# A change to a kernel

A Trainium2 kernel in raw Bass. Each change is traced through the code before it is run; then its result is given, and at the end why.

## The inputs

From the reference program:

~~~python
kernel_name = 'mk_decoder_preln_d1_seqx_r4_e2fa70'
~~~

The reference program's inputs, by name, type and shape:

~~~text
x: float32 [32, 128, 512]
ctx_512: float32 [32, 128, 128]
L0_attn_Wr: float32 [512, 512]
L0_attn_br: float32 [512]
L0_attn_Wk: float32 [512, 512]
L0_attn_bk: float32 [512]
L0_attn_Wv: float32 [512, 512]
L0_attn_bv: float32 [512]
L0_attn_Wg: float32 [512, 512]
L0_attn_bg: float32 [512]
L0_attn_Wo: float32 [512, 512]
L0_attn_bo: float32 [512]
L0_attn_ln_g: float32 [512]
L0_attn_ln_b: float32 [512]
L0_attn_maa_k: float32 [512]
L0_attn_maa_v: float32 [512]
L0_attn_maa_r: float32 [512]
L0_attn_maa_g: float32 [512]
L0_attn_time_decay: float32 [32]
L0_attn_time_faaaa: float32 [32]
L0_ffn_ln_w: float32 [512]
L0_ffn_ln_b: float32 [512]
L0_ffn_W1: float32 [2048, 512]
L0_ffn_b1: float32 [2048]
L0_ffn_W2: float32 [512, 2048]
L0_ffn_b2: float32 [512]
~~~

## The kernel

This version passes the check below. Parts that the changes do not touch are left out, as marked.

~~~python
from contextlib import ExitStack
import numpy as np
import concourse.bass as bass
# ... lines 4 to 10 stand in the diff
ACT = mybir.ActivationFunctionType
AX_X = mybir.AxisListType.X
P = 128
NSEQ = 32
T = 128
C = 512
KT = C // P
H = 32
D = C // H
NKV = 8
GQ = H // NKV
FF = 4 * C
FT = FF // P
# ... lines 24 to 26 left out
PIECES = 16
BLK = 32
EPS = 1e-5
# ... lines 30 to 39 stand in the diff
COLUMNS = ("bv", "bk", "br", "bg", "ln_g", "ln_b", "maa_v", "maa_k", "maa_r", "maa_g")
ROWS = ("bo", "ffn_ln_w", "ffn_ln_b", "b2")
def build(nc, x, ctx_in, weights, w12, columns, rows, heads, b1, masks_in, out):
    with ExitStack() as ctx:
        def sb(name, shape, dtype=F32):
            return ctx.enter_context(nc.sbuf_tensor(name, shape, dtype))
        named = {}
        def sem(name):
            if name not in named:
                named[name] = ctx.enter_context(nc.semaphore(name))
            return named[name]
        rt = ctx.enter_context(nc.psum_tensor("rt", [P, 4 * 512], F32))
        bank_a, bank_b, bank_o, bank_y = (ctx.enter_context(nc.psum_tensor(f"bank_{k}", [P, 512], F32)) for k in "aboy")
        def rtb(g):
            return rt[:, g * 512:(g + 1) * 512]
        wt = {k: sb(f"w_{k}", [P, KT, C]) for k in R_WEIGHTS}
        w1q = sb("w1q", [P, FT, KT, P], BF16)
        w2q = sb("w2q", [P, FT, C], BF16)
# ... lines 58 to 63 left out
        row = {k: sb(f"r_{k}", [P, C]) for k in ROWS}
        bv_row = sb("bv_row", [P, C])
# ... lines 66 to 72 left out
        b1row = sb("b1row", [P, FF])
        xin = [sb(f"xin{i}", [P, C]) for i in range(3)]
# ... lines 75 to 77 left out
        rstd = {k: sb(f"rstd_{k}", [P, 1]) for k in "qxfg"}
# ... lines 79 to 92 left out
        x1 = [sb(f"x1_{i}", [P, C]) for i in range(2)]
# ... lines 94 to 105 left out
        rden = sb("rden", [P, H])
# ... lines 107 to 125 stand in the diff
        atts = [att[:, :, :, :, :],
# ... lines 127 to 136 stand in the diff
            return ap.bitcast(U16).rearrange("p (b two) -> p b two", two=2)[:, :, 1]
        def squares_of(ap):
            return ap.rearrange("p g m k t -> p (g m) k t")
        def by_kind(ap):
            return ap.rearrange("p (k t) -> p k t", k=3).unsqueeze(1).to_broadcast([P, 8, 3, HALF])
        def by_head(ap, i):
            return ap[:, 24 * i:24 * i + 24].rearrange("p (q k) -> p q k", k=3).unsqueeze(3).to_broadcast([P, 8, 3, HALF])
        def per_col(ap):
            return ap.unsqueeze(2).to_broadcast([P, KT, T])
        block = ctx.enter_context(nc.Block())
        @block.sync
        def _(e):
            once = {"masks": (masks[:, :], masks_in), "columns": (all_columns[:, :, :], columns),
                    "heads": (per_head[:, :], heads), "Wv": (wv_rows, weights["Wv"]), "b1": (b1row[:, :], b1)}
            for k in R_WEIGHTS[1:]:
                once[k] = (wt[k][:, :, :], weights[k])
            def load(name):
                dst, src = once[name]
                e.dma_start(dst, src).then_inc(sem(f"sp_{name}"), 16)
            def load_row(k):
# ... lines 157 to 164 stand in the diff
                load_x(n)
# ... lines 166 to 190 left out
            def sums_gathered(n, i, src):
                if n:
                    e.wait_ge(sem("pe_dT"), n)
                e.dma_start(oden[D * i:D * i + D, :], src[D:P:32, :, :].rearrange("g j t -> g (j t)")).then_inc(sem(f"sp_oden{i}"), 16)
# ... lines 195 to 208 left out
            def w12_turned(n):
                e.wait_ge(sem("dve_w_q"), n + 1)
                k, half = n // 2 % 4, n % 2
                if n < 8:
                    dst = w1q[:, 4 * k + 2 * half:4 * k + 2 * half + 2, :, :].rearrange("p m k n -> p (m k) n")
                else:
                    dst = w2q[:, 8 * half:8 * half + 8, k * P:(k + 1) * P]
                e.dma_start(dst, wq[n % 2], transpose=True).then_inc(sem(f"sp_wT{n % 2}"), 16)
            def hidden_turned(n):
# ... lines 218 to 221 left out
                e.dma_start(hqT[:, :, :], h_bf, transpose=True).then_inc(sem("sp_hqT"), 16)
            def gelu_turned(n, i):
# ... lines 224 to 230 stand in the diff
                e.dma_start(out[n], x2[n % 3][:, :]).then_inc(sem(f"sp_out{n % 3}"), 16)
# ... lines 232 to 252 left out
            load_row("ffn_ln_b")
# ... lines 254 to 258 left out
            load("b1")
# ... lines 260 to 262 left out
            load_row("b2")
# ... lines 264 to 633 left out
        def _(e):
# ... lines 635 to 639 left out
            def centre_values():
# ... lines 641 to 643 left out
                for f in range(KT):
                    for c in range(KT):
                        at = f * C + c * P
                        e.matmul(rtb(c)[:, f * P:(f + 1) * P], wv_rows[:, at:at + P], centre[:, :], start=True, stop=True)
                    done = e.matmul(bank_y[:, f * P:(f + 1) * P], col["bv"][:, f:f + 1].to_broadcast([P, P]), centre[:, :],
# ... lines 649 to 658 left out
            def project(name, n, bank, mixed_by):
# ... lines 660 to 662 left out
                for m in range(KT):
                    for c in range(KT):
                        done = e.matmul(bank[:, m * T:(m + 1) * T], wt[f"W{name}"][:, c, m * P:(m + 1) * P],
# ... lines 666 to 683 left out
            def values_r(n, i):
# ... lines 685 to 689 left out
                for mm in range(2):
                    m = 2 * i + mm
                    for g in range(4):
                        done = e.matmul(bank_y[32 * g:32 * g + 32, m * T:m * T + HALF], vp[:, 4 * m + g, :],
                                        atts[i][:, g, mm, 0, :], start=True, stop=True)
                    for a in range(2):
                        for g in range(4):
                            at = a * H * D + 2 * D * (4 * m + g)
                            done = e.matmul(bank_y[32 * g:32 * g + 32, m * T + HALF:(m + 1) * T], vz[:, at:at + 2 * D],
# ... lines 699 to 752 left out
            def up(n, j, bank):
                e.wait_ge(sem("sp_hqT"), 16 * (n + 1))
                if n == 0:
                    for k in (2 * j, 2 * j + 1):
                        e.wait_ge(sem(f"sp_wT{k % 2}"), turned(k))
# ... lines 758 to 761 left out
            def down(n, i):
                e.wait_ge(sem(f"sp_gqT{i}"), 16 * (n + 1))
                if n == 0:
                    e.wait_ge(sem(f"sp_wT{i}"), turned(14 + i))
# ... lines 766 to 1803 left out
        def _(e):
            def norm_stats(name, src):
                e.bn_stats(stats[name][:, :], src).then_inc(sem(f"dve_mv_{name}"), 1)
            def norm_mv(name, n):
# ... lines 1808 to 1812 left out
                if name != "g":
                    e.wait_ge(sem(f"dve_mv_{name}"), 3 * n + 2)
                    e.tensor_scalar(shift[name][:, 0:1], mv[name][:, 0:1], -1.0, None,
                                    ALU.mult).then_inc(sem(f"dve_mv_{name}"), 1)
# ... lines 1817 to 1822 left out
            def stats_f(n):
                e.wait_ge(sem("pool_x2"), n + 1)
                norm_stats("f", x2[n % 3][:, :])
            def stats_g(n):
                e.wait_ge(sem("act_a"), n + 1)
                norm_stats("g", a_bf[n % 2][:, :])
            def differences(n):
                e.wait_ge(sem("act_xT"), n + 1)
                e.tensor_tensor(xx[:, :, :], xT[:, :, 0:T], xT[:, :, 1:T + 1], ALU.subtract).then_inc(sem("dve_xx"), 1)
            def mixed(n, name):
# ... lines 1833 to 1835 left out
                for c in range(KT):
                    done = e.scalar_tensor_tensor(mix[name][:, c, :], xx[:, c, :], col[f"maa_{name}"][:, c:c + 1],
                                                  xT[:, c, 1:T + 1], ALU.mult, ALU.add)
                done.then_inc(sem(f"dve_mix{name}"), 1)
            def spread_v(n):
# ... lines 1841 to 1847 left out
                e.tensor_tensor(
                    vz[:, :].rearrange("p (b n) -> p b n", b=2)[:, :, 0:H * D].rearrange("p b (a c) -> p a b c", c=2 * D)[:, :, :, 0:D],
                    bank_a[:, :].rearrange("p (a b d) -> p a b d", b=2, d=D),
                    bv_row[:, :].rearrange("p (a b d) -> p a b d", b=2, d=D), ALU.add).then_inc(sem("dve_vz"), 1)
            def decayed(n, i):
# ... lines 1853 to 1857 left out
                e.tensor_tensor(atts[i].rearrange("p g m k t -> p g (m k t)"),
                                rt[:, :].rearrange("p (g n) -> p g n", g=4)[:, :, 0:6 * HALF],
                                wm[:, i, :, :, :, :].rearrange("p g m k t -> p g (m k t)"), ALU.mult).then_inc(sem(f"dve_Ra{i}"), 1)
            def gate(n):
                e.wait_ge(sem("act_gt"), n + 1)
                e.wait_ge(sem("act_gh"), n + 1)
                e.scalar_tensor_tensor(gt[:, :, :], gt[:, :, :], 1.0, gh[:, :, :], ALU.add,
                                       ALU.mult).then_inc(sem("dve_gate"), 1)
            def scaled_y(n):
                e.wait_ge(sem("pool_rsG"), n + 1)
                e.tensor_tensor(yT[:, :, :], heads4(bank_y[:, :]), gt[:, :, :], ALU.mult).then_inc(sem("dve_yz"), 1)
            def gated_y(n):
                e.wait_ge(sem("dve_yz"), n + 1)
                e.tensor_tensor(yT[:, :, :], yT[:, :, :], gh[:, :, :], ALU.add).then_inc(sem("dve_yT"), 1)
            def first_sum(n):
# ... lines 1873 to 1876 left out
                e.tensor_tensor(x1[n % 2][:, :], bank_y[:, :], xin[n % 3][:, :], ALU.add).then_inc(sem("dve_x1"), 1)
            def maxima(n, i):
# ... lines 1879 to 1881 left out
                e.tensor_reduce(negm[:, 0:H].rearrange("p (g a j) -> p g j a", g=4, a=2)[:, :, 2 * i:2 * i + 2, :],
                                rt[:, :].rearrange("p (g j a s) -> p g j a s", g=4, j=2, a=2), AX_X, ALU.max,
# ... lines 1884 to 1890 left out
            def normalise_o(n):
# ... lines 1892 to 1895 left out
                e.tensor_tensor(x2[n % 3][:, :].rearrange("p (h j d) -> p h j d", h=NKV, d=D),
                                bank_o[:, :].rearrange("p (j h d) -> p h j d", j=GQ, d=D),
                                rden[:, :].rearrange("p (h j) -> p h j", j=GQ).unsqueeze(3).to_broadcast([P, NKV, GQ, D]),
                                ALU.mult).then_inc(sem("dve_nm"), 1)
            def weighted(n):
                e.wait_ge(sem("dve_mv_g"), 2 * n + 2)
                if n == 0:
                    e.wait_ge(sem("sp_rows"), 16 * 4)
                    e.wait_ge(sem("sp_wT1"), turned(15))
                e.scalar_tensor_tensor(hw[:, :], a_bf[n % 2][:, :], mv["g"][:, 0:1], row["ffn_ln_w"][:, :],
                                       ALU.subtract, ALU.mult).then_inc(sem("dve_hchain"), 1)
            def hidden(n):
                e.wait_ge(sem("dve_hchain"), 6 * n + 1)
                e.wait_ge(sem("act_rs_g"), 2 * n + 2)
                if n:
# ... lines 1911 to 1944 stand in the diff
                if j >= 2:
                    e.wait_ge(sem(f"act_ge{j - 2}"), n + 1)
                elif n:
# ... lines 1948 to 1996 stand in the diff
                e.tensor_tensor(squares_of(wm[:, i, :, :, :, :]), by_kind(minus_dist), by_head(rate, i), ALU.mult).then_inc(sem(f"dve_distance{i}"), 1)
            def bonus_added(i):
                e.wait_ge(sem(f"act_wm{i}"), 1)
                e.wait_ge(sem("pool_diagonal"), i + 1)
                half = wm[:, i, :, :, :, :].rearrange("p g m k t -> p (g m k t)")
                e.tensor_tensor(half, half, att[:, :, :, :, :].rearrange("p g m k t -> p (g m k t)"), ALU.add).then_inc(sem("dve_wm"), 1)
            def halves():
                e.wait_ge(sem("sp_columns"), 16)
                e.wait_ge(sem("sp_masks"), 16)
                e.tensor_scalar(half_bg[:, :], col["bg"], 0.5, None, ALU.mult)
                e.tensor_scalar(half_ln[:, 0, :], col["ln_g"], 0.5, None, ALU.mult)
                e.tensor_scalar(half_ln[:, 1, :], col["ln_b"], 0.5, None, ALU.mult).then_inc(sem("dve_columns"), 1)
# ... lines 2009 to 2108 left out
            hidden(0)
# ... lines 2110 to 2115 stand in the diff
            norm_mv("q", 4)
# ... lines 2117 to 2144 left out
            hidden_pow2(1)
# ... lines 2146 to 2151 stand in the diff
            gelu_pow2(0, 1)
# ... lines 2153 to 2190 left out
            hidden_max(2)
# ... lines 2192 to 2197 stand in the diff
            stats_x(4)
# ... lines 2199 to 2232 left out
            hidden_pow2(3)
# ... lines 2234 to 2239 stand in the diff
            gelu_round(2, 1)
# ... lines 2241 to 2274 left out
            hidden_pow2(4)
# ... lines 2276 to 2281 stand in the diff
            norm_mv("q", 8)
# ... lines 2283 to 2315 left out
            hidden(5)
# ... lines 2317 to 2322 stand in the diff
            spread_v(8)
# ... lines 2324 to 2358 left out
            hidden(6)
# ... lines 2360 to 2365 stand in the diff
            gelu_round(5, 1)
# ... lines 2367 to 2399 left out
            hidden(7)
# ... lines 2401 to 2406 stand in the diff
            gelu_quantised(6, 0)
# ... lines 2408 to 2443 left out
            hidden(8)
# ... lines 2445 to 2450 stand in the diff
            spread_v(11)
# ... lines 2452 to 2486 left out
            hidden_max(9)
# ... lines 2488 to 2493 stand in the diff
            gelu_pow2(8, 1)
# ... lines 2495 to 2529 left out
            hidden(10)
# ... lines 2531 to 2536 stand in the diff
            scaled_y(12)
# ... lines 2538 to 2572 left out
            hidden_max(11)
# ... lines 2574 to 2579 stand in the diff
            scaled_y(13)
# ... lines 2581 to 2615 left out
            hidden(12)
# ... lines 2617 to 2622 stand in the diff
            spread_v(15)
# ... lines 2624 to 2658 left out
            mixed(16, "v")
# ... lines 2660 to 2665 stand in the diff
            scaled_y(15)
# ... lines 2667 to 2701 left out
            hidden(14)
# ... lines 2703 to 2708 stand in the diff
            spread_v(17)
# ... lines 2710 to 2744 left out
            hidden(15)
# ... lines 2746 to 2751 stand in the diff
            gated_y(17)
# ... lines 2753 to 2788 left out
# ... lines 2789 to 2794 stand in the diff
# ... lines 2795 to 2831 left out
# ... lines 2832 to 2837 stand in the diff
# ... lines 2838 to 2874 left out
# ... lines 2875 to 2880 stand in the diff
# ... lines 2881 to 2917 left out
# ... lines 2918 to 2923 stand in the diff
# ... lines 2924 to 2960 left out
# ... lines 2961 to 2966 stand in the diff
# ... lines 2967 to 3004 left out
# ... lines 3005 to 3010 stand in the diff
# ... lines 3011 to 3046 left out
# ... lines 3047 to 3052 stand in the diff
# ... lines 3053 to 3086 left out
            hidden(23)
# ... lines 3088 to 3093 stand in the diff
            gelu_quantised(22, 0)
# ... lines 3095 to 3133 left out
            hidden(24)
# ... lines 3135 to 3140 stand in the diff
            first_sum(26)
# ... lines 3142 to 3181 left out
            hidden_max(25)
# ... lines 3183 to 3188 stand in the diff
            gelu_quantised(24, 1)
# ... lines 3190 to 3221 left out
            hidden_pow2(26)
# ... lines 3223 to 3228 stand in the diff
            gelu_round(25, 1)
# ... lines 3230 to 3264 left out
            gelu_max(26, 1)
# ... lines 3266 to 3271 stand in the diff
            norm_mv("q", 31)
# ... lines 3273 to 3308 left out
            hidden_pow2(28)
# ... lines 3310 to 3315 stand in the diff
            stats_x(30)
# ... lines 3317 to 3345 left out
            scaled_y(31)
# ... lines 3347 to 3352 stand in the diff
            norm_mv("x", 31)
# ... lines 3354 to 3378 left out
            hidden(30)
# ... lines 3380 to 3385 stand in the diff
            up_out(30, 0, bank_a)
# ... lines 3387 to 3398 left out
            hidden(31)
# ... lines 3400 to 3405 stand in the diff
            gelu_quantised(30, 0)
# ... lines 3407 to 3426 left out
        def _(e):
# ... lines 3428 to 3434 left out
            def rstd_exp(name, n):
                per = 2 if name == "g" else 3
                e.wait_ge(sem(f"act_rs_{name}"), per * n + 1)
                e.activation(rstd[name][:, :], logv[name][:, :], ACT.Exp, scale=-0.5).then_inc(sem(f"act_rs_{name}"), 1)
                if name != "g":
                    e.wait_ge(sem(f"dve_mv_{name}"), 3 * n + 3)
                    e.wait_ge(sem(f"act_rs_{name}"), 3 * n + 2)
                    e.activation(shift[name][:, 1:2], shift[name][:, 0:1], ACT.Copy,
                                 scale=rstd[name][:, 0:1]).then_inc(sem(f"act_rs_{name}"), 1)
            def normalise_q(n):
# ... lines 3445 to 3448 left out
                e.activation(xn, xin[n % 3][:, :], ACT.Identity, bias=shift["q"][:, 1:2],
                             scale=rstd["q"][:, 0:1]).then_inc(sem("act_xn"), 1)
            def normalise_x(n):
# ... lines 3452 to 3454 left out
                e.activation(xq[:, :, :].rearrange("p j (h d) -> p j h d", d=D),
                             x1[n % 2][:, :].rearrange("p (h j d) -> p j h d", j=GQ, d=D), ACT.Identity,
                             bias=shift["x"][:, 1:2], scale=rstd["x"][:, 0:1]).then_inc(sem("act_xq"), 1)
            def normalise_f(n):
                e.wait_ge(sem("act_rs_f"), 3 * n + 3)
                if n >= 2:
                    e.wait_ge(sem("dve_res"), n - 1)
                e.activation(a_bf[n % 2][:, :], x2[n % 3][:, :], ACT.Identity, bias=shift["f"][:, 1:2],
                             scale=rstd["f"][:, 0:1]).then_inc(sem("act_a"), 1)
# ... lines 3464 to 3471 left out
            def x_turned(n):
# ... lines 3473 to 3476 left out
                e.activation(xT[:, :, 1:T + 1], heads4(bank_o[:, :]), ACT.Copy).then_inc(sem("act_xT"), 1)
# ... lines 3478 to 3486 left out
            def gate_tanh(n):
# ... lines 3488 to 3490 left out
                for m in range(KT):
                    done = e.activation(gt[:, m, :], bank_b[:, m * T:(m + 1) * T], ACT.Tanh,
                                        bias=half_bg[:, m:m + 1], scale=0.5)
# ... lines 3494 to 3502 left out
            def squares(n):
# ... lines 3504 to 3506 left out
                e.activation(yT[:, :, :], heads4(bank_y[:, :]), ACT.Square).then_inc(sem("act_sq"), 1)
# ... lines 3508 to 3511 left out
            def head_rstd(n):
                e.wait_ge(sem("act_expv"), 2 * n + 1)
                e.activation(yT[:, :, :], yT[:, :, :], ACT.Exp, scale=-0.5).then_inc(sem("act_expv"), 1)
            def queries_x(n):
# ... lines 3516 to 3520 left out
                e.activation(qdense[:, :, :], heads4(rtb(0)), ACT.Copy).then_inc(sem("act_qdense"), 1)
            def maxima_turned(n):
# ... lines 3523 to 3525 left out
                e.activation(negT[:, :], bank_o[0:H, 0:T], ACT.Copy).then_inc(sem("act_neg"), 1)
            def weights_x(n, i):
# ... lines 3528 to 3532 left out
                e.activation(pT[:, :, :].rearrange("p g n -> p (g n)"), rt[:, :], ACT.Exp,
                             scale=float(D) ** -0.5).then_inc(sem(f"act_ex{i}"), 1)
            def out_even(n):
# ... lines 3536 to 3540 left out
                e.activation(odense[:, :, :], heads4(bank_o[:, :]), ACT.Copy).then_inc(sem("act_oT0"), 1)
            def out_odd(n):
# ... lines 3543 to 3546 left out
                e.activation(oT[:, :, :], heads4(bank_o[:, :]), ACT.Copy).then_inc(sem("act_oT1"), 1)
            def values_copied(n):
# ... lines 3549 to 3552 left out
                e.activation(vp[0:HALF, :, :], vz[0:HALF, 0:H * D].rearrange("p (q c) -> p q c", q=PAIRS),
                             ACT.Copy).then_inc(sem("act_vp"), 1)
            def gelu(n, j):
                e.wait_ge(sem(f"dve_ze{j}"), n + 1)
# ... lines 3557 to 3571 stand in the diff
                e.activation(bv_row[:, :], bank_y[:, :], ACT.Copy).then_inc(sem("act_Wv"), 1)
# ... lines 3573 to 4743 left out
        def _(e):
            def mixed(n, name):
# ... lines 4746 to 4748 left out
                for c in range(KT):
                    done = e.tensor_scalar(mix[name][:, c, :], xx[:, c, :], col[f"maa_{name}"][:, c:c + 1], 1.0,
                                           ALU.mult, ALU.mult)
                done.then_inc(sem(f"pool_part{name}"), 1)
                e.wait_ge(sem(f"pool_part{name}"), n + 1)
                e.tensor_tensor(mix[name][:, :, :], mix[name][:, :, :], xT[:, :, 1:T + 1],
                                ALU.add).then_inc(sem(f"pool_mix{name}"), 1)
            def by_parity(n):
# ... lines 4757 to 4762 left out
                e.tensor_scalar(rz[:, :, 0:2, :], rT[:, :, :].rearrange("p k (e t) -> p k e t", e=2), parity[:, 0:1], 1.0,
                                ALU.mult, ALU.mult)
                e.tensor_scalar(rz[:, :, 2, :], rT[:, :, HALF:T], parity[:, 1:2], 1.0, ALU.mult, ALU.mult)
                e.tensor_scalar(rz[:, :, 3, :], rT[:, :, 0:HALF], parity[:, 1:2], 1.0, ALU.mult,
                                ALU.mult).then_inc(sem("pool_rz"), 1)
            def with_bias(n):
# ... lines 4769 to 4772 left out
                e.tensor_tensor(xin[n % 3][:, :], xin[n % 3][:, :], row["bo"][:, :], ALU.add).then_inc(sem("pool_xb"), 1)
            def gate_parts(n):
                e.wait_ge(sem("dve_gate"), n + 1)
                e.tensor_tensor(gh[:, :, :], gt[:, :, :], per_col(half_ln[:, 1, :]), ALU.mult).then_inc(sem("pool_G2"), 1)
                e.wait_ge(sem("pool_G2"), n + 1)
                e.tensor_tensor(gt[:, :, :], gt[:, :, :], per_col(half_ln[:, 0, :]), ALU.mult).then_inc(sem("pool_G1"), 1)
            def gate_rstd(n):
                e.wait_ge(sem("act_expv"), 2 * n + 2)
                e.wait_ge(sem("pool_G1"), n + 1)
                e.tensor_tensor(gt[:, :, :], gt[:, :, :], yT[:, :, :], ALU.mult).then_inc(sem("pool_rsG"), 1)
            def second_sum(n):
# ... lines 4784 to 4800 stand in the diff
                else:
                    e.wait_ge(sem("sp_masks"), 16)
                    e.wait_ge(sem("sp_heads"), 16)
                e.tensor_tensor(squares_of(att[:, :, :, :, :]), by_kind(on_diagonal), by_head(bonus, i), ALU.mult).then_inc(sem("pool_diagonal"), 1)
            def zeros():
                e.memset(vz[:, :], 0.0)
                e.memset(xT[:, :, 0:1], 0.0)
# ... lines 4808 to 4813 stand in the diff
                e.wait_ge(sem("dve_columns"), 1)
# ... lines 4815 to 4850 left out
# ... lines 4851 to 4856 stand in the diff
# ... lines 4857 to 5153 left out
def constants():
    s, t = np.arange(P)[:, None], np.arange(T)[None, :]
    head = np.arange(P) // D
    distance = np.where(s < t, s + 1 - t, -NEVER)
    kinds = [np.concatenate([distance[:HALF, :HALF]] * 2)] + [distance[:, HALF:]] * 2
    diagonals = [np.concatenate([np.eye(HALF)] * 2)] + [np.eye(P)[:, HALF:]] * 2
    return np.concatenate([
        np.eye(P),
        (head[:, None] == head[None, :]) / D,
        np.eye(P) - (head[:, None] == head[None, :]) / D,
        *kinds, *diagonals,
        head[:, None] % 2 == np.arange(2),
    ], 1).astype(np.float32)
def kernel(**inputs):
# ... lines 5168 to 5171 left out
    def give(name, a):
        arrays[name] = np.ascontiguousarray(a)
        return nc.dram_tensor(name, arrays[name].shape, mybir.dt.from_np(arrays[name].dtype),
                              kind="ExternalInput").ap()
    get = lambda k: np.asarray(inputs[k])
    x = give("x", get("x"))
    heads_of = np.zeros((NSEQ, T, NKV, 2 * D), np.float32)
    heads_of[..., :D] = get("ctx_512").reshape(NSEQ, T, NKV, D)
    heads_of[..., D] = 1.0
    turned = heads_of.reshape(NSEQ, T, 4, 2, 2 * D).transpose(0, 2, 4, 3, 1)
    alone = np.zeros((NSEQ, 4, 2, D, 2, T), np.float32)
    for a in range(2):
        alone[:, :, a, :, a, :] = turned[:, :, :D, a, :]
# ... lines 5185 to 5192 stand in the diff
    rows = {k: give(f"row_{k}", get(v).reshape(1, C)).to_broadcast([P, C]) for k, v in names.items()}
    pairs = np.arange(H).reshape(2, 2, 4, 2).transpose(0, 2, 1, 3).reshape(PAIRS, 2)
# ... lines 5195 to 5201 stand in the diff
    result = run_bass_kernel_spmd(nc, [arrays], core_ids=[0])
    return result.results[0]["out"]
~~~

## The check

Each version is built for the chip and then run in the instruction-level simulator with its race detector on. The run must end, and the outputs must be finite and agree with the reference within bounds. A version can fail by a data race, a semaphore race, a deadlock, NaN or inf, wrong values, a read of memory that it has not written, or a refusal by the build. The simulator fills memory that was never written with NaN and refuses most reads of bytes that still belong to an earlier tile.

## Change 1, to the kernel above

~~~diff
--- before.py
+++ after.py
@@ -4,7 +4,7 @@
 from concourse import mybir
 F32 = mybir.dt.float32
 BF16 = mybir.dt.bfloat16
-FP16 = mybir.dt.float16
+I16 = mybir.dt.int16
 U16 = mybir.dt.uint16
 I8 = mybir.dt.int8
 ALU = mybir.AluOpType
@@ -30,10 +30,9 @@
 EPS_HEAD = 64e-5
 LEAST_RATE, MOST_RATE, NEVER = 1e-12, 1e4, 1e16
 EXP_BITS = 0x7F80
-LEAST_HALF = 0x0080
-TO_INT = 5 * 0x0080
-TOP = 127.0 / 32.0
-MAGIC16 = 48.0
+LEAST = 2.0 ** -126
+STEPS, MOST = 32.0, 127.0
+UNSCALE = 2.0 ** -20
 TABLE_EXP = "natural_log_exp_and_others"
 TABLE_GELU = "gelu_apprx_tanh_and_others"
 R_WEIGHTS = ("Wv", "Wk", "Wr", "Wg", "Wo")
@@ -107,19 +106,21 @@
         x2 = [sb(f"x2_{i}", [P, C]) for i in range(3)]
         a_bf = [sb(f"a{i}", [P, C], BF16) for i in range(2)]
         hw = sb("hw", [P, C])
-        hz = sb("hz", [P, 2 * C], BF16)
-        h_bf = hz[:, 0:C]
-        h_int = hw[:, 0:C // 4].bitcast(I8)
-        z_bf = [hz[:, C:2 * C], sb("z_bf", [P, C], BF16)[:, :]]
-        o_bf = sb("o_bf", [P, C], BF16)
+        hz = sb("hz", [P, 2 * C + C // BLK], BF16)
+        h_bf, h_all, z_even = hz[:, 0:C], hz[:, 0:C + C // BLK], hz[:, C + C // BLK:]
+        zo = sb("zo", [P, 2 * C], BF16)
+        z_bf, o_bf = [z_even, zo[:, 0:C]], zo[:, C:2 * C]
         hqT = sb("hqT", [P, KT, T], BF16)
-        gmem = sb("gmem", [P, FF])
-        g_bf = gmem[:, 0:FF // 2].bitcast(BF16)
-        gqT = gmem[:, FF // 2:FF].bitcast(BF16).rearrange("p (t n) -> p t n", t=FT)
-        wst = [gmem[:, i * (FF // 2):(i + 1) * (FF // 2)] for i in range(2)]
-        w_int = [w[:, 0:FF // 8].bitcast(I8) for w in wst]
-        wq = [hz[:, :], hw[:, :].bitcast(BF16)]
-        sizes = (("h", 16), ("g0", 32), ("g1", 32), ("w0", 32), ("w1", 32))
+        FH, FA = FF // 2, FF // 2 + FF // 2 // BLK
+        gmem = sb("gmem", [P, 2 * FA])
+        g_all = [gmem[:, i * FA // 2:(i + 1) * FA // 2].bitcast(BF16) for i in range(2)]
+        g_bf = [g[:, 0:FH] for g in g_all]
+        gqT = gmem[:, FA:FA + FH].bitcast(BF16).rearrange("p (t n) -> p t n", t=FT)
+        w_all = [gmem[:, i * FA:(i + 1) * FA] for i in range(2)]
+        wst = [w[:, 0:FH] for w in w_all]
+        w_int = [t[:, :].bitcast(I16) for t in (x2[2], zo)]
+        wq = [hz[:, 0:2 * C], hw[:, :].bitcast(BF16)]
+        sizes = (("h", 16), ("g0", 32), ("g1", 32))
         amax = {k: sb(f"amax_{k}", [P, n]) for k, n in sizes}
         unit, pow2 = ({k: sb(f"{name}_{k}", [P, n], BF16) for k, n in sizes} for name in ("unit", "pow2"))
         wv_rows = pT[:, :, :].rearrange("p g n -> p (g n)")
@@ -127,10 +128,20 @@
                 wv_rows[:, 0:24 * HALF].rearrange("p (g m k t) -> p g m k t", g=4, m=2, k=3)]
         def turned(n):
             return 16 * (n // 2 + 1)
-        def blocks(ap):
-            return ap.rearrange("p (b k) -> p b k", k=BLK)
+        def steps(ap, nb):
+            return ap.rearrange("p (k b) -> p k b", b=nb)
+        def blocks(ap, nb):
+            return ap.rearrange("p (k b) -> p b k", b=nb)
         def per_block(ap, nb):
-            return ap[:, 0:nb].unsqueeze(2).to_broadcast([P, nb, BLK])
+            return ap[:, 0:nb].unsqueeze(1).to_broadcast([P, BLK, nb])
+        def pieces_out(n):
+            if n < 8:
+                return wq[n % 2].rearrange("p (m k b) -> p k m b", m=2, b=C // BLK)
+            return steps(wq[n % 2], 32)
+        def pieces_in(n, ap):
+            if n < 8:
+                return ap.rearrange("p k (m b) -> p k m b", m=2)
+            return ap
         def heads4(ap):
             return ap.rearrange("p (h t) -> p h t", h=4)
         def upper(ap):
@@ -157,8 +168,8 @@
                 e.dma_start(row[k][:, :], rows[k]).then_inc(sem("sp_rows"), 16)
             def load_w12(n):
                 if n >= 2:
-                    e.wait_ge(sem("dve_w_q"), n - 1)
-                e.dma_start(wst[n % 2], w12[n // 2, :, n % 2 * (FF // 2):(n % 2 + 1) * (FF // 2)]).then_inc(sem(f"sp_w{n % 2}"), 16)
+                    e.wait_ge(sem("act_w_int"), n - 1)
+                e.dma_start(wst[n % 2], w12[n // 2, :, n % 2 * FH:(n % 2 + 1) * FH]).then_inc(sem(f"sp_w{n % 2}"), 16)
             def next_x(n):
                 if n >= 3:
                     e.wait_ge(sem("dve_x1"), n - 2)
@@ -224,7 +235,7 @@
                 e.wait_ge(sem(f"dve_gq{i}"), n + 1)
                 if n:
                     e.wait_ge(sem(f"pe_down{i}"), n)
-                e.dma_start(gqT[:, 8 * i:8 * i + 8, :], g_bf[:, 2 * C * i:2 * C * (i + 1)],
+                e.dma_start(gqT[:, 8 * i:8 * i + 8, :], g_bf[i],
                             transpose=True).then_inc(sem(f"sp_gqT{i}"), 16)
             def store(n):
                 e.wait_ge(sem("pool_y"), n + 1)
@@ -1911,34 +1922,38 @@
                     e.wait_ge(sem("sp_hqT"), 16 * n)
                 else:
                     e.wait_ge(sem("sp_wT0"), turned(14))
-                e.scalar_tensor_tensor(h_bf, hw[:, :], rstd["g"][:, 0:1], row["ffn_ln_b"][:, :],
-                                       ALU.mult, ALU.add).then_inc(sem("dve_hchain"), 1)
-            def block_max(key, src, after, n, name):
+                by_block = "p (b k) -> p b k"
+                e.scalar_tensor_tensor(blocks(h_bf, 16), hw[:, :].rearrange(by_block, b=16), rstd["g"][:, 0:1],
+                                       row["ffn_ln_b"][:, :].rearrange(by_block, b=16), ALU.mult,
+                                       ALU.add).then_inc(sem("dve_hchain"), 1)
+            def block_max(key, src, nb, after, n, name):
                 e.wait_ge(sem(after), n)
-                e.tensor_reduce(amax[key][:, :], blocks(src), AX_X, ALU.max,
+                e.tensor_reduce(amax[key][:, 0:nb], blocks(src, nb), AX_X, ALU.max,
                                 apply_absolute_value=True).then_inc(sem(name), 1)
-            def block_floor(key, name, n, steps):
-                e.wait_ge(sem(name), n)
-                e.tensor_scalar(upper(amax[key][:, :]), upper(amax[key][:, :]), LEAST_HALF + steps, steps,
-                                ALU.max, ALU.subtract).then_inc(sem(name), 1)
             def block_pow2(key, name, n):
                 e.wait_ge(sem(name), n)
                 bits = upper(amax[key][:, :])
                 e.tensor_scalar(pow2[key][:, :].bitcast(U16), bits, EXP_BITS, None, ALU.bitwise_and)
                 return e.tensor_scalar(unit[key][:, :].bitcast(U16), bits, EXP_BITS, EXP_BITS,
                                        ALU.bitwise_and, ALU.bitwise_xor)
+            def to_steps(half):
+                return e.tensor_scalar(half.bitcast(I16), half, STEPS, MOST, ALU.mult, ALU.min)
             def hidden_max(n):
-                block_max("h", h_bf, "dve_hchain", 6 * n + 2, "dve_hchain")
+                if n == 0:
+                    e.wait_ge(sem("pool_floors"), 1)
+                block_max("h", h_all, 16, "dve_hchain", 6 * n + 2, "dve_hchain")
             def hidden_pow2(n):
-                block_floor("h", "dve_hchain", 6 * n + 3, TO_INT)
-                block_pow2("h", "dve_hchain", 6 * n + 4).then_inc(sem("dve_hchain"), 1)
+                block_pow2("h", "dve_hchain", 6 * n + 3).then_inc(sem("dve_hchain"), 1)
             def hidden_scale(n):
+                e.wait_ge(sem("dve_hchain"), 6 * n + 4)
+                e.tensor_tensor(steps(h_bf, 16), steps(h_bf, 16), per_block(unit["h"], 16),
+                                ALU.mult).then_inc(sem("dve_hchain"), 1)
+            def hidden_round(n):
                 e.wait_ge(sem("dve_hchain"), 6 * n + 5)
-                e.tensor_tensor(blocks(h_int), blocks(h_bf), per_block(unit["h"], 16),
-                                ALU.mult).then_inc(sem("dve_hchain"), 1)
+                to_steps(h_bf).then_inc(sem("dve_hchain"), 1)
             def hidden_quantised(n):
                 e.wait_ge(sem("dve_hchain"), 6 * n + 6)
-                e.tensor_tensor(blocks(h_bf), blocks(h_int), per_block(pow2["h"], 16),
+                e.tensor_tensor(steps(h_bf, 16), steps(h_bf.bitcast(I16), 16), per_block(pow2["h"], 16),
                                 ALU.mult).then_inc(sem("dve_hq"), 1)
             def up_out(n, j, bank):
                 e.wait_ge(sem(f"pe_z{j}"), n + 1)
@@ -1948,49 +1963,46 @@
                     e.wait_ge(sem(f"act_ge{j + 2}"), n)
                 else:
                     e.wait_ge(sem("sp_b1"), 16)
-                e.scalar_tensor_tensor(z_bf[j % 2], bank[:, :], 0.25, b1row[:, j * C:(j + 1) * C], ALU.mult,
+                e.scalar_tensor_tensor(z_bf[j % 2], bank[:, :], UNSCALE, b1row[:, j * C:(j + 1) * C], ALU.mult,
                                        ALU.add).then_inc(sem(f"dve_ze{j}"), 1)
             def gelu_max(n, i):
                 e.wait_ge(sem(f"act_ge{2 * i}"), n + 1)
-                block_max(f"g{i}", g_bf[:, 2 * C * i:2 * C * (i + 1)], f"act_ge{2 * i + 1}", n + 1, f"dve_gchain{i}")
+                if n == 0:
+                    e.wait_ge(sem("pool_floors"), 1)
+                block_max(f"g{i}", g_all[i], 32, f"act_ge{2 * i + 1}", n + 1, f"dve_gchain{i}")
             def gelu_pow2(n, i):
-                block_floor(f"g{i}", f"dve_gchain{i}", 4 * n + 1, 0)
-                block_pow2(f"g{i}", f"dve_gchain{i}", 4 * n + 2).then_inc(sem(f"dve_gchain{i}"), 1)
+                block_pow2(f"g{i}", f"dve_gchain{i}", 3 * n + 1).then_inc(sem(f"dve_gchain{i}"), 1)
             def gelu_round(n, i):
-                half = g_bf[:, 2 * C * i:2 * C * (i + 1)]
                 e.wait_ge(sem(f"pool_gsc{i}"), n + 1)
-                e.tensor_scalar(half.bitcast(FP16), half, TOP, MAGIC16, ALU.min, ALU.add).then_inc(sem(f"dve_gchain{i}"), 1)
+                to_steps(g_bf[i]).then_inc(sem(f"dve_gchain{i}"), 1)
             def gelu_quantised(n, i):
-                half = g_bf[:, 2 * C * i:2 * C * (i + 1)]
-                e.wait_ge(sem(f"dve_gchain{i}"), 4 * n + 4)
-                e.scalar_tensor_tensor(blocks(half), blocks(half.bitcast(FP16)), MAGIC16, per_block(pow2[f"g{i}"], 32),
-                                       ALU.subtract, ALU.mult).then_inc(sem(f"dve_gq{i}"), 1)
+                e.wait_ge(sem(f"dve_gchain{i}"), 3 * n + 3)
+                e.tensor_tensor(steps(g_bf[i], 32), steps(g_bf[i].bitcast(I16), 32), per_block(pow2[f"g{i}"], 32),
+                                ALU.mult).then_inc(sem(f"dve_gq{i}"), 1)
             def second_out(n):
                 e.wait_ge(sem("pe_down1"), n + 1)
                 if n:
                     e.wait_ge(sem("dve_res"), n)
                     e.wait_ge(sem("pool_y"), n)
-                e.scalar_tensor_tensor(o_bf[:, :], bank_y[:, :], 0.25, row["b2"][:, :], ALU.mult,
+                e.scalar_tensor_tensor(o_bf, bank_y[:, :], UNSCALE, row["b2"][:, :], ALU.mult,
                                        ALU.add).then_inc(sem("dve_o"), 1)
             def residual(n):
                 e.wait_ge(sem("dve_o"), n + 1)
                 if n:
                     e.wait_ge(sem("pool_y"), n)
-                e.tensor_tensor(o_bf[:, :], a_bf[n % 2][:, :], o_bf[:, :], ALU.add).then_inc(sem("dve_res"), 1)
+                e.tensor_tensor(o_bf, a_bf[n % 2][:, :], o_bf, ALU.add).then_inc(sem("dve_res"), 1)
             def w12_scale(n):
-                key = f"w{n % 2}"
+                key = f"g{n % 2}"
                 e.wait_ge(sem(f"sp_w{n % 2}"), 16 * (n // 2 + 1))
-                e.tensor_reduce(amax[key][:, :], blocks(wst[n % 2]), AX_X, ALU.max,
+                e.tensor_reduce(amax[key][:, :], blocks(w_all[n % 2], 32), AX_X, ALU.max,
                                 apply_absolute_value=True).then_inc(sem("dve_wchain"), 1)
-                block_floor(key, "dve_wchain", 2 * n + 1, TO_INT)
-                block_pow2(key, "dve_wchain", 2 * n + 2).then_inc(sem("dve_w_pow2"), 1)
+                block_pow2(key, "dve_wchain", n + 1).then_inc(sem("dve_w_pow2"), 1)
             def w12_quantise(n):
-                key = f"w{n % 2}"
                 e.wait_ge(sem("act_w_int"), n + 1)
                 if n >= 2:
                     e.wait_ge(sem(f"sp_wT{n % 2}"), turned(n - 2))
-                e.tensor_tensor(blocks(wq[n % 2]), blocks(w_int[n % 2]), per_block(pow2[key], 32),
-                                ALU.mult).then_inc(sem("dve_w_q"), 1)
+                e.tensor_tensor(pieces_out(n), pieces_in(n, steps(w_int[n % 2], 32)),
+                                pieces_in(n, per_block(pow2[f"g{n % 2}"], 32)), ALU.mult).then_inc(sem("dve_w_q"), 1)
             def distances(i):
                 e.wait_ge(sem("dve_rate"), 1)
                 e.wait_ge(sem("sp_masks"), 16)
@@ -2110,6 +2122,7 @@
             hidden_max(0)
             hidden_pow2(0)
             hidden_scale(0)
+            hidden_round(0)
             hidden_quantised(0)
             spread_v(3)
             first_sum(2)
@@ -2146,6 +2159,7 @@
             gelu_round(0, 0)
             scaled_y(3)
             hidden_scale(1)
+            hidden_round(1)
             gelu_quantised(0, 0)
             hidden_quantised(1)
             gated_y(3)
@@ -2192,6 +2206,7 @@
             hidden_pow2(2)
             gelu_max(1, 1)
             hidden_scale(2)
+            hidden_round(2)
             hidden_quantised(2)
             gelu_pow2(1, 1)
             first_sum(4)
@@ -2234,6 +2249,7 @@
             scaled_y(5)
             gated_y(5)
             hidden_scale(3)
+            hidden_round(3)
             norm_mv("q", 7)
             gelu_quantised(2, 0)
             hidden_quantised(3)
@@ -2276,6 +2292,7 @@
             gelu_round(3, 0)
             gelu_quantised(3, 0)
             hidden_scale(4)
+            hidden_round(4)
             hidden_quantised(4)
             spread_v(7)
             scaled_y(6)
@@ -2317,6 +2334,7 @@
             hidden_max(5)
             hidden_pow2(5)
             hidden_scale(5)
+            hidden_round(5)
             hidden_quantised(5)
             gelu_pow2(4, 1)
             scaled_y(7)
@@ -2360,6 +2378,7 @@
             hidden_max(6)
             hidden_pow2(6)
             hidden_scale(6)
+            hidden_round(6)
             hidden_quantised(6)
             gelu_pow2(5, 1)
             spread_v(9)
@@ -2401,6 +2420,7 @@
             hidden_max(7)
             hidden_pow2(7)
             hidden_scale(7)
+            hidden_round(7)
             hidden_quantised(7)
             gelu_pow2(6, 1)
             gelu_round(6, 0)
@@ -2445,6 +2465,7 @@
             hidden_max(8)
             hidden_pow2(8)
             hidden_scale(8)
+            hidden_round(8)
             gelu_max(7, 1)
             hidden_quantised(8)
             scaled_y(10)
@@ -2488,6 +2509,7 @@
             mixed(12, "v")
             hidden_pow2(9)
             hidden_scale(9)
+            hidden_round(9)
             hidden_quantised(9)
             gelu_max(8, 1)
             stats_q(13)
@@ -2531,6 +2553,7 @@
             hidden_max(10)
             hidden_pow2(10)
             hidden_scale(10)
+            hidden_round(10)
             hidden_quantised(10)
             gelu_max(9, 1)
             spread_v(13)
@@ -2574,6 +2597,7 @@
             mixed(14, "v")
             hidden_pow2(11)
             hidden_scale(11)
+            hidden_round(11)
             hidden_quantised(11)
             gelu_max(10, 1)
             spread_v(14)
@@ -2617,6 +2641,7 @@
             hidden_max(12)
             hidden_pow2(12)
             hidden_scale(12)
+            hidden_round(12)
             hidden_quantised(12)
             gelu_max(11, 1)
             scaled_y(14)
@@ -2660,6 +2685,7 @@
             hidden_max(13)
             hidden_pow2(13)
             hidden_scale(13)
+            hidden_round(13)
             hidden_quantised(13)
             gelu_max(12, 1)
             stats_q(17)
@@ -2703,6 +2729,7 @@
             hidden_max(14)
             hidden_pow2(14)
             hidden_scale(14)
+            hidden_round(14)
             hidden_quantised(14)
             gelu_max(13, 1)
             stats_q(18)
@@ -2746,6 +2773,7 @@
             hidden_max(15)
             hidden_pow2(15)
             hidden_scale(15)
+            hidden_round(15)
             hidden_quantised(15)
             gelu_max(14, 1)
             scaled_y(17)
@@ -2789,6 +2817,7 @@
             hidden_max(16)
             hidden_pow2(16)
             hidden_scale(16)
+            hidden_round(16)
             hidden_quantised(16)
             gelu_max(15, 1)
             spread_v(19)
@@ -2832,6 +2861,7 @@
             hidden_max(17)
             hidden_pow2(17)
             hidden_scale(17)
+            hidden_round(17)
             hidden_quantised(17)
             gelu_max(16, 1)
             spread_v(20)
@@ -2875,6 +2905,7 @@
             hidden_max(18)
             hidden_pow2(18)
             hidden_scale(18)
+            hidden_round(18)
             hidden_quantised(18)
             gelu_max(17, 1)
             scaled_y(20)
@@ -2918,6 +2949,7 @@
             hidden_max(19)
             hidden_pow2(19)
             hidden_scale(19)
+            hidden_round(19)
             hidden_quantised(19)
             gelu_max(18, 1)
             scaled_y(21)
@@ -2961,6 +2993,7 @@
             hidden_max(20)
             hidden_pow2(20)
             hidden_scale(20)
+            hidden_round(20)
             hidden_quantised(20)
             gelu_max(19, 1)
             stats_q(24)
@@ -3005,6 +3038,7 @@
             hidden_max(21)
             hidden_pow2(21)
             hidden_scale(21)
+            hidden_round(21)
             hidden_quantised(21)
             gelu_max(20, 1)
             scaled_y(23)
@@ -3047,6 +3081,7 @@
             hidden_max(22)
             hidden_pow2(22)
             hidden_scale(22)
+            hidden_round(22)
             hidden_quantised(22)
             gelu_max(21, 1)
             spread_v(25)
@@ -3088,6 +3123,7 @@
             hidden_max(23)
             hidden_pow2(23)
             hidden_scale(23)
+            hidden_round(23)
             hidden_quantised(23)
             gelu_max(22, 1)
             gelu_round(22, 0)
@@ -3135,6 +3171,7 @@
             hidden_max(24)
             hidden_pow2(24)
             hidden_scale(24)
+            hidden_round(24)
             hidden_quantised(24)
             gelu_round(23, 0)
             gelu_quantised(23, 0)
@@ -3183,6 +3220,7 @@
             first_sum(27)
             hidden_pow2(25)
             hidden_scale(25)
+            hidden_round(25)
             stats_x(27)
             hidden_quantised(25)
             gelu_round(24, 1)
@@ -3223,6 +3261,7 @@
             scaled_y(28)
             gelu_pow2(25, 1)
             hidden_scale(26)
+            hidden_round(26)
             gated_y(28)
             hidden_quantised(26)
             spread_v(29)
@@ -3266,6 +3305,7 @@
             hidden_max(27)
             hidden_pow2(27)
             hidden_scale(27)
+            hidden_round(27)
             hidden_quantised(27)
             gelu_pow2(26, 1)
             first_sum(29)
@@ -3310,6 +3350,7 @@
             gated_y(30)
             gelu_round(27, 1)
             hidden_scale(28)
+            hidden_round(28)
             hidden_quantised(28)
             gelu_quantised(27, 1)
             first_sum(30)
@@ -3347,6 +3388,7 @@
             gated_y(31)
             hidden_pow2(29)
             hidden_scale(29)
+            hidden_round(29)
             hidden_quantised(29)
             first_sum(31)
             stats_x(31)
@@ -3380,6 +3422,7 @@
             hidden_max(30)
             hidden_pow2(30)
             hidden_scale(30)
+            hidden_round(30)
             hidden_quantised(30)
             second_out(29)
             residual(29)
@@ -3400,6 +3443,7 @@
             hidden_max(31)
             hidden_pow2(31)
             hidden_scale(31)
+            hidden_round(31)
             hidden_quantised(31)
             gelu_max(30, 1)
             gelu_round(30, 0)
@@ -3557,15 +3601,19 @@
                 if n:
                     e.wait_ge(sem(f"sp_gqT{j // 2}"), 16 * n)
                 else:
-                    e.wait_ge(sem("dve_w_q"), PIECES)
-                e.activation(g_bf[:, j * C:(j + 1) * C], z_bf[j % 2], ACT.Gelu_apprx_tanh).then_inc(sem(f"act_ge{j}"), 1)
+                    e.wait_ge(sem("pool_floors"), 1)
+                e.activation(g_bf[j // 2][:, j % 2 * C:(j % 2 + 1) * C], z_bf[j % 2],
+                             ACT.Gelu_apprx_tanh).then_inc(sem(f"act_ge{j}"), 1)
             def decays(i):
                 half = wm[:, i, :, :, :, :].rearrange("p g m k t -> p (g m k t)")
                 e.wait_ge(sem(f"dve_distance{i}"), 1)
                 e.activation(half, half, ACT.Exp).then_inc(sem(f"act_wm{i}"), 1)
             def w12_rounded(n):
                 e.wait_ge(sem("pool_w_scale"), n + 1)
-                e.activation(w_int[n % 2], wst[n % 2], ACT.Copy).then_inc(sem("act_w_int"), 1)
+                if n >= 2:
+                    e.wait_ge(sem("dve_w_q"), n - 1)
+                e.activation(w_int[n % 2].bitcast(I8)[:, 1::2], wst[n % 2], ACT.Copy,
+                             scale=STEPS).then_inc(sem("act_w_int"), 1)
             def centred():
                 e.wait_ge(sem("pe_centred"), 1)
                 e.activation(wt["Wv"][:, :, :].rearrange("p k n -> p (k n)"), rt[:, :], ACT.Copy).then_inc(sem("act_Wv"), 1)
@@ -4784,17 +4832,23 @@
                 e.wait_ge(sem("dve_nm"), n + 1)
                 e.tensor_tensor(x2[n % 3][:, :], x2[n % 3][:, :], x1[n % 2][:, :], ALU.add).then_inc(sem("pool_x2"), 1)
             def gelu_scale(n, i):
-                half = g_bf[:, 2 * C * i:2 * C * (i + 1)]
-                e.wait_ge(sem(f"dve_gchain{i}"), 4 * n + 3)
-                e.tensor_tensor(blocks(half), blocks(half), per_block(unit[f"g{i}"], 32),
+                e.wait_ge(sem(f"dve_gchain{i}"), 3 * n + 2)
+                e.tensor_tensor(steps(g_bf[i], 32), steps(g_bf[i], 32), per_block(unit[f"g{i}"], 32),
                                 ALU.mult).then_inc(sem(f"pool_gsc{i}"), 1)
             def last_sum(n):
                 e.wait_ge(sem("dve_res"), n + 1)
-                e.tensor_tensor(x2[n % 3][:, :], x2[n % 3][:, :], o_bf[:, :], ALU.add).then_inc(sem("pool_y"), 1)
+                e.tensor_tensor(x2[n % 3][:, :], x2[n % 3][:, :], o_bf, ALU.add).then_inc(sem("pool_y"), 1)
             def w12_scaled(n):
-                w = blocks(wst[n % 2])
+                w = steps(wst[n % 2], 32)
                 e.wait_ge(sem("dve_w_pow2"), n + 1)
-                e.tensor_tensor(w, w, per_block(unit[f"w{n % 2}"], 32), ALU.mult).then_inc(sem("pool_w_scale"), 1)
+                e.tensor_tensor(w, w, per_block(unit[f"g{n % 2}"], 32), ALU.mult).then_inc(sem("pool_w_scale"), 1)
+            def floors():
+                e.wait_ge(sem("act_w_int"), PIECES)
+                e.wait_ge(sem("sp_wT0"), turned(14))
+                e.memset(h_all[:, C:], LEAST)
+                for g in g_all:
+                    done = e.memset(g[:, FH:], LEAST)
+                done.then_inc(sem("pool_floors"), 1)
             def bonuses(i):
                 if i:
                     e.wait_ge(sem("dve_wm"), 1)
@@ -4808,6 +4862,10 @@
                 e.memset(qx[:, :, :, :], 0.0)
                 e.memset(negm[:, H:], 0.0)
                 e.memset(oden[:, :], 0.0)
+                for w in w_all:
+                    e.memset(w[:, FH:], LEAST)
+                for w in w_int:
+                    e.memset(w.bitcast(F32), 0.0)
                 e.memset(eps[:, :], EPS)
                 e.memset(eps_head[:, :], EPS_HEAD).then_inc(sem("pool_zeros"), 1)
                 e.wait_ge(sem("sp_columns"), 16)
@@ -4851,6 +4909,7 @@
             second_sum(0)
             by_parity(3)
             w12_scaled(15)
+            floors()
             mixed(3, "g")
             gate_rstd(2)
             with_bias(3)
@@ -5185,8 +5244,9 @@
     ctx_in = give("ctx", np.stack([v.reshape(NSEQ, P, 2 * P) for v in (heads_of, turned, alone)], 2))
     weights = {k: give(k, get(f"L0_attn_{k}").T.reshape(KT, P, C).transpose(1, 0, 2)) for k in R_WEIGHTS[1:]}
     weights["Wv"] = give("Wv", get("L0_attn_Wv").reshape(KT, P, C).transpose(1, 0, 2))
-    w1 = get("L0_ffn_W1").reshape(4, 4, P, C).transpose(0, 2, 1, 3).reshape(4, P, FF)
-    w12 = give("w12", np.concatenate([w1, get("L0_ffn_W2").reshape(4, P, FF)]))
+    steps_out = np.arange(FF).reshape(2, FF // 2 // BLK, BLK).transpose(0, 2, 1).reshape(FF)
+    w1 = get("L0_ffn_W1")[steps_out].reshape(4, 2, 2, P, C // BLK, BLK).transpose(0, 3, 1, 5, 2, 4).reshape(4, P, FF)
+    w12 = give("w12", np.concatenate([w1, get("L0_ffn_W2")[:, steps_out].reshape(4, P, FF)]))
     columns = give("columns", np.stack([get(f"L0_attn_{k}").reshape(KT, P).T for k in COLUMNS], 1))
     names = {"bo": "L0_attn_bo", "ffn_ln_w": "L0_ffn_ln_w", "ffn_ln_b": "L0_ffn_ln_b",
              "b2": "L0_ffn_b2"}
@@ -5195,7 +5255,7 @@
     order = np.stack([np.concatenate([pairs[:, a:a + 1], pairs], 1).reshape(3 * PAIRS) for a in range(2)])
     heads = np.concatenate([get("L0_attn_time_decay")[order], get("L0_attn_time_faaaa")[order]], 1)
     heads = give("heads", np.repeat(heads, HALF, 0))
-    b1 = give("b1", get("L0_ffn_b1").reshape(1, FF)).to_broadcast([P, FF])
+    b1 = give("b1", get("L0_ffn_b1")[steps_out].reshape(1, FF)).to_broadcast([P, FF])
     masks_in = give("const_masks", constants())
     out = nc.dram_tensor("out", (NSEQ, T, C), F32, kind="ExternalOutput").ap()
     build(nc, x, ctx_in, weights, w12, columns, rows, heads, b1, masks_in, out)
~~~

### Trace

1. Hunks in order.
   - Constants: `I16`, `LEAST`, `STEPS`, `MOST` and `UNSCALE` replace the FP16 magic and the step offset.
   - Buffers: `hz`, `zo`, `gmem`, `g_all`, `w_all`, and `w_int` on `x2[2]` and `zo`. The `w0`/`w1` sizes are dropped.
   - Views: `steps`, `blocks`, `per_block`, `pieces_out`, `pieces_in`.
   - Sync: `load_w12` waits `act_w_int`; `gelu_turned` reads `g_bf[i]`.
   - Vector: the floors are gone, `hidden_round` is added 32 times, `dve_gchain` goes from 4 to 3 per trip and `dve_wchain` from 2 to 1.
   - Scalar: `gelu` waits `pool_floors`; `w12_rounded` writes odd bytes.
   - Pool: new `floors()`, extra memsets in `zeros()`.
   - Host: `steps_out` permutes W1, W2 and b1.

2. Sizes. `hz` is 1040 bf16: `h_bf` 0:512, floor 512:528, `z_even` 528:1040. FH = 1024 and FA = 1056. `gmem` is 2112 fp32. `g_all[0]` is fp32 0:528 (1056 bf16) and `g_all[1]` is 528:1056. `gqT` is 1056:2080, giving 2048 bf16 = 16 × 128. `x2[2]` and `zo` are 2048 bytes each, or 1024 int16. SBUF change: +32 (hz) + 256 (gmem) − 512 (amax, unit, pow2 of w0 and w1), so the total shrinks. Transpose offsets 2112 and 4224 bytes within `gmem` are multiples of 32, as the Trainium skill's DMA page asks within SBUF.

3. Does the arithmetic still scale back? With exponent field E, `unit` is 2^(128−E) and `pow2` is 2^(E−127). x·unit lies below 4, times 32 lies below 128, and `min 127` caps it. The integer times `pow2` is x·2^6. For weights the byte goes to `bitcast(I8)[:, 1::2]`, the high byte, so the int16 is 256 times larger and the weight carries 2^14. The product carries 2^20, which `UNSCALE = 2.0 ** -20` removes for both matmuls. The multiplication by `unit` is a power of two and exact in bf16; q·256·2^k has at most 8 significant bits, also exact. Closed.

4. Zero blocks: E must be at least 1. The reduce covers 33 steps (528/16, 1056/32), the 33rd being `LEAST`, 0x0080 in bf16. For E = 1 `unit` is 2^127, finite. Closed by the extra step, provided the floor is written first (steps 9 and 10).

5. Is the permutation consistent? W1 becomes [4, P, half, k32, m2, b16]; a piece is (k, m, b), read as `(k b)` with b = 32, so each of 32 columns gathers 32 consecutive input channels of one m. `pieces_out` writes `(m k b)`, so channel 32b+k stands at 16k+b. `hidden` reads `hw` as `(b k)` and writes `blocks(h_bf, 16)`, also 16k+b. Output rows follow `steps_out`: position half·1024 + 32k + b is unit half·1024 + 32b + k. b1 and W2's columns use the same array, and `g_all[i]` is blocked as `(k b)`. Shapes agree at [P,32,2,16] for n < 8 and [P,32,32] after. Matches.

6. Counts on `dve_hchain`: weighted 6n+1, hidden 6n+2, max 6n+3, pow2 6n+4, scale 6n+5, round 6n+6. The waits are 6n+1, 6n+2, 6n+3, 6n+4, 6n+5, 6n+6. n = 0, 15 and 31 agree, and `hidden_round` is inserted after each scale. `dve_gchain`: max 3n+1, pow2 3n+2, Pool's wait 3n+2, round 3n+3, quantised waits 3n+3. `dve_wchain`: one per piece, wait n+1. Agree.

7. Piece pipeline. `load_w12(2)` waits `act_w_int` ≥ 1: ACT has read `wst[0]`, and the DVE and Pool uses precede ACT by `dve_w_pow2` and `pool_w_scale`. `w12_rounded(2)` waits `dve_w_q` ≥ 1, so `w_int[0]` has been read. Could `w12_scale(2)` overwrite `pow2["g0"]` before `w12_quantise(0)` reads it? The earlier load waited `dve_w_q` n−1, so in the unchanged call order quantise(0) must precede scale(2). Both are DVE; between them stands `wait_ge(dve_wchain, 3)` on a later DVE instruction, and the Trainium skill gives VectorE a strict FIFO queue. Closed.

8. Aliases after the last piece. `x2[2]` is first needed by `normalise_o(2)`, which depends on `first_sum(2)`, called after `hidden_quantised(0)`. By then `weighted(0)` has waited `sp_wT1` turned(15), behind `dve_w_q` 16. `zo` is written by `up_out(0, 1)`, later still. `gelu(0, 0)` writes fp32 0:256 of `gmem`, over `wst[0]`; `pool_floors` implies `act_w_int` ≥ 16, so every read of `wst` is over. The keys `g0`/`g1` are reused only after Pool's `w12_scaled(15)`. Closed.

9. `floors()` on Pool waits `act_w_int` 16 and `sp_wT0` 128. It writes `hz` 512:528, part of `wq[0]`, whose last transpose is piece 14: covered. It writes `gmem` 512:528 and 1040:1056, the latter inside `w_all[0]`'s floor, last read by scale(14), before `act_w_int` 15. Can it deadlock with `hidden_max(0)`? `weighted(0)` already needed `dve_w_q` 16, hence Pool's `w12_scaled(15)` and everything before it; `hidden(0)` already needed `sp_wT0` 128. So `floors()` can finish without any DVE work after `hidden(0)`. No cycle. `h_bf` 0:512 and `z_even` from 528 never touch the floor.

10. Weight floors: `zeros()` memsets `w[:, FH:]` on Pool; `w12_scale(0)` reads `w_all[0]` whole on DVE but waits only `sp_w0`. Is there an ordering? It must come from an earlier DVE wait that implies `pool_zeros`. One candidate is `differences(0)`, which waits `act_xT`; that follows the normalisation, which presumably uses Pool's `eps`. `bonus_added`, waiting `pool_diagonal`, is another. Whether the first `w12_scale` call follows one of these is in the lines left out, DVE 2009 to 2108. Printed lines show no violation, so it stays open.

11. `w_int` zeros: ACT writes after `pool_w_scale` 1. If `zeros()` leads the Pool program, as its name and `pool_zeros` suggest, the memset precedes it on the same queue, each core keeping its own partitions. The low byte is never rewritten until the aliases take over.

12. Operand legality. ACT writes int8 with a byte step, and 1-byte dtypes may start anywhere by the Trainium skill's SBUF page. `to_steps` is in place with equal 2-byte widths and one access pattern, so no shifted overlap arises. Every tensor operand has at most three free dims. No new operand is in PSUM for Pool. Conversion to int16 rounds as the earlier int8 conversion did.

13. Weighing: scales, permutation, counts and aliases all agree. The riskiest new access is the DVE read of the weight floors (step 10), whose ordering with Pool's memset rests on unseen call order; were it missing, the version would fail by a data race or by a read of memory that it has not written. The second, `floors()` over `wq[0]` and `wst`, is closed by `e.wait_ge(sem("sp_wT0"), turned(14))` and `e.wait_ge(sem("act_w_int"), PIECES)`. A pass is forecast, with that race as the remaining doubt.

Verdict before the run: it passes the check (chance of passing: 73 in 100).

### Result

The version passed the check. It also gave the right result on a Trainium2 chip.

## Why change 1 passed

A near version failed with a data race:

~~~text
RaceCondition: Single-core race (core 0)
WRITE(hz) without proper synchronization with prior op READ(hz) that updates sp_wT0 to 128, but this WRITE only waited on sp_wT0 >= 112. The prior op is SDMA packets on HWDGE queue of SP (qSPDynamicHW) engines 0,1,2,3,4,5,6,7,8,9,10,11,12,13,14,15 (#66 on engine 0).
Prior Instruction I-174 :  SP DmaTransposeAnt wait:S[dve_w_q]>=15 out=[dt.bfloat16@w2q_set+384:[[8192, 128], [512, 8], [1, 128]]] in=[dt.bfloat16@hz_set:[[1040, 128], [1, 1024]]] tile_src_rows=16 tile_src_cols=128  update:S[sp_wT0]+=16
Current Instruction I-19341 :  PL Memset wait:S[dve_w_q]>=16 out=[dt.bfloat16@hz_set+512:[[1040, 128], [1, 16]]] mode=Const constant=128 
~~~

From that version to this one:

~~~diff
--- before.py
+++ after.py
@@ -4844,5 +4844,6 @@
                 e.tensor_tensor(w, w, per_block(unit[f"g{n % 2}"], 32), ALU.mult).then_inc(sem("pool_w_scale"), 1)
             def floors():
-                e.wait_ge(sem("dve_w_q"), PIECES)
+                e.wait_ge(sem("act_w_int"), PIECES)
+                e.wait_ge(sem("sp_wT0"), turned(14))
                 e.memset(h_all[:, C:], LEAST)
                 for g in g_all:
~~~

The near version broke in `floors()`. Its first memset, `e.memset(h_all[:, C:], LEAST)`, fills `hz` columns 512 to 527. Those 16 columns also lie inside `wq[0]`, which is `hz[:, 0:2 * C]`, so the even weight pieces pass through them. The last even piece is 14; its transpose DMA reads columns 0 to 1023 of `hz` and raises `sp_wT0` to 128.

The line that keeps this right is `e.wait_ge(sem("sp_wT0"), turned(14))`: `turned(14)` is 16 * (14 // 2 + 1) = 128, the full count of that DMA.

The near version waited only on `dve_w_q` reaching 16. That says the pieces were written, not that the DMA had read them. The message shows it: the Pool Memset on `hz_set+512` had only `sp_wT0 >= 112`, while I-174, the DMA reading `hz`, brings it to 128. The rule is in the message, and the DMA skill page agrees: only the full increment says that the DMA is done.

The other wait, `act_w_int` at 16, covers the memsets in `gmem`: the last reads of `wst` are ACT's, and DVE's reads of the floor columns beside it come earlier in the same chain. `gelu(0, 0)`, which overwrites `wst[0]`, is held behind both by `pool_floors`.

The trace in hindsight. The forecast was right. Step 9 decided it: it names `hz` 512:528 as part of `wq[0]` and closes it with `sp_wT0` 128, the very wait the near version lacked.

Step 2 holds: `g_all[1]` starts at fp32 528, which is byte 2112, and `gqT` starts at fp32 1056, which is byte 4224.

Step 10 rested on left-out DVE lines, and step 11 on the guess that `zeros()` leads the Pool program. The pass settles in the simulator that the weight floors are ordered before `w12_scale(0)` and the `w_int` zeros before ACT's writes; the run on a chip gave the right result as well.

To carry over. When a memset lands in a buffer that a DMA reads under another name, check that it waits for that DMA's full completion count, not only for the semaphore of the engine that filled the buffer.
